# A change to a kernel

A Trainium2 kernel in raw Bass. Each change is traced through the code before it is run; then its result is given, and at the end why.

## The inputs

The reference program's inputs, by name, type and shape:

~~~text
L0_attn_x: float32 [32, 512, 256]
L0_attn_Wq: float32 [256, 256]
L0_attn_bq: float32 [256]
L0_attn_Wk: float32 [256, 256]
L0_attn_bk: float32 [256]
L0_attn_Wv: float32 [256, 256]
L0_attn_bv: float32 [256]
L0_attn_Wo: float32 [256, 256]
L0_attn_bo: float32 [256]
L0_ffn_router_w: float32 [8, 256]
L0_ffn_router_bias: float32 [8]
L0_ffn_sw1: float32 [256, 512]
L0_ffn_sw3: float32 [256, 512]
L0_ffn_sw2: float32 [512, 256]
L0_ffn_ew1: float32 [8, 256, 256]
L0_ffn_ew2: float32 [8, 256, 256]
~~~

## The kernel

This version passes the check below.

~~~python
import concourse.bass as bass
from concourse import mybir
from contextlib import ExitStack
F32 = mybir.dt.float32
F16 = mybir.dt.float16
U32 = mybir.dt.uint32
ACT = mybir.ActivationFunctionType
ALU = mybir.AluOpType
AX = mybir.AxisListType
NB, L, D = 32, 512, 256
H, DH = 16, 16
HS, HR, NE = 512, 256, 8
P = 128
NT = L // P
KT = D // P
MS = HS // P
MR = HR // P
EPS = 1e-5
WS = 64.0
SM = float(DH) ** -0.5
QK0 = 0
WV0 = QK0 + KT * 2 * D
WO0 = WV0 + KT * D
SA0 = WO0 + KT * D
SB0 = SA0 + KT * HS
SD0 = SB0 + KT * HS
EU0 = SD0 + MS * D
ED0 = EU0 + NE * KT * HR
RW0 = ED0 + NE * MR * D
WCOLS = RW0 + KT * NE
NCH = 7
CH = WCOLS // NCH
assert CH * NCH == WCOLS and CH <= 4 * L
NS = H * 2
NQ = 16
KR = 66
FIRST_HALF = (
    ["V0", "V1", "OT3", "D2", "AT0", "AT1", "D3", "WO0", "WO1", "LNO1", "D4", "D5", "LNO2", "D6", "D7", "LNC1",
     "D8", "D9", "LNC2", "D10", "D11", "XT0", "XT1"]
    + [f"D{n}" for n in range(12, 16)] + ["LNF1", "U0", "U1", "LNF2"] + [f"U{n}" for n in range(2, 14)]
    + ["LNA1", "U14", "MT", "U15", "LNA2"] + [f"S{n}" for n in range(2 * MS)]
)
BETWEEN = {1: ["XA0"], 2: ["XA1"], 3: ["RT"], 4: ["Q0"], 5: ["GATE"], 6: ["OT0"], 7: ["Q1"], 8: ["DS0"], 9: ["Q2"],
           10: ["OT1"], 11: ["DS1"], 12: ["Q3"], 13: ["D0"], 14: ["OT2"], 15: ["D1"]}
EARLY = ("DS0", "DS1", "D0", "D1")
SCORES_AT = "21101000110000000000000001110010122222212221000000000000"
def stage_of(item):
    if item[:2] in ("OT",):
        return "c" if item == "OT3" else "b"
    if item[0] == "V" or item == "MT":
        return "b"
    if item in EARLY:
        return "c"
    if item[0] == "D" or item[:3] == "LNF":
        return "d"
    if item[:2] == "XA" or item[0] == "Q" or item[:3] == "LNA":
        return "a"
    return "c"
SHIFT = {"a": 1, "b": 0, "c": -1, "d": -2}
USES_BANK = ("OT", "V", "DS", "AT", "D", "WO", "XT", "U", "S", "MT", "XA", "RT", "Q")
def uses_bank(item):
    return not item.startswith("LN") and item != "GATE"
def first_half():
    done = 0
    for n, item in enumerate(FIRST_HALF):
        upto = done + int(SCORES_AT[n])
        yield range(done, upto), item
        done = upto
    assert done == NS
class Step:
    def __init__(self, i, at, base, per):
        self.i, self.at, self.base, self.per = i, at, base, per
        self.has = {s: 0 <= at + SHIFT[s] < NB for s in SHIFT}
        self.plan, self.used = {}, [0, 0, 0]
        order = [x for _, x in first_half()] + [x for n in range(NQ) for x in BETWEEN.get(n, [])]
        n = 0
        for item in order:
            if uses_bank(item) and self.has[stage_of(item)]:
                self.plan[item] = (n % 3, self.used[n % 3])
                self.used[n % 3] += 1
                n += 1
    def count(self, stage, per, c):
        return self.i * per + (SHIFT[stage] * per + c)
    def first(self, stage):
        return self.at + SHIFT[stage] == 0
    def bank(self, item):
        return self.plan[item][0]
    def nth(self, item):
        bank, nth = self.plan[item]
        n = self.base[bank] + nth + 1
        return n if self.per is None else self.i * self.per[bank] + (n - self.at * self.per[bank])
    def refills(self, item):
        return self.base[self.plan[item][0]] + self.plan[item][1] > 0
def steps():
    base, out = [0, 0, 0], []
    for at in range(-1, NB + 2):
        s = Step(at, at, list(base), None)
        out.append(s)
        base = [b + u for b, u in zip(base, s.used)]
    return out
LOOP = (2, NB - 2)
def walk(eng, body):
    every = steps()
    for s in every:
        if s.at < LOOP[0] or s.at > LOOP[1]:
            body(s)
        elif s.at == LOOP[0]:
            with eng.Fori(LOOP[0], LOOP[1] + 1) as i:
                body(Step(i, s.at, s.base, list(s.used)))
def block_program(nc, x, wall, bqk, rows, tabs, iota, ident, zeros, out):
    ctx = ExitStack()
    with ctx:
        def sb(name, shape, dt):
            return ctx.enter_context(nc.sbuf_tensor(name, shape, dt))
        def sem(name):
            return ctx.enter_context(nc.semaphore(name))
        w_hi = sb("w_hi", [P, WCOLS], F16)
        w_lo = sb("w_lo", [P, WCOLS], F16)
        ident32 = sb("ident32", [P, P], F32)
        ident16 = sb("ident16", [P, P], F16)
        bqk_sb = sb("bqk_sb", [P, 4], F32)
        rows_sb = sb("rows_sb", [P, 2 * D + NE], F32)
        tabs_sb = sb("tabs_sb", [P, 2, L], F32)
        iota_sb = sb("iota_sb", [P, NE], F32)
        minus_half = sb("minus_half", [P, NT], F32)
        bv_b, bo_b, rb_b = rows_sb[:, 0:D], rows_sb[:, D:2 * D], rows_sb[:, 2 * D:]
        xin = sb("xin", [P, NT, D], F32)
        xnT_h = sb("xnT_h", [P, KT, L], F16)
        xnT_l = sb("xnT_l", [P, KT, L], F16)
        rope = sb("rope", [P, 2, L], F32)
        hid = rope
        rot_h = sb("rot_h", [P, 2, 2, L], F16)
        rot_l = sb("rot_l", [P, 2, 2, L], F16)
        qS = sb("qS", [P, H, L], F16)
        kS = sb("kS", [P, H, L], F16)
        vaug = sb("vaug", [P, NT, H, 32], F32)
        negm = sb("negm", [P, NT, H], F32)
        mcols = sb("mcols", [P, NT, 2 * H], F16)
        mrows = sb("mrows", [2 * H, L], F16)
        probs = sb("probs", [P, 2, 4, L], F32)
        oT = sb("oT", [P, 2, L], F32)
        recip = sb("recip", [P, 4, NT * 4], F32)
        tok = sb("tok", [P, NT, D], F32)
        cT_h = sb("cT_h", [P, KT, L], F16)
        cT_l = sb("cT_l", [P, KT, L], F16)
        x1 = sb("x1", [P, NT, D], F32)
        x1old = sb("x1old", [P, NT, D], F32)
        eh_h = sb("eh_h", [P, NE * MR, L], F16)
        eh_l = sb("eh_l", [P, NE * MR, L], F16)
        sh_h = sb("sh_h", [P, MS, L], F16)
        sh_l = sb("sh_l", [P, MS, L], F16)
        y = sb("y", [P, NT, D], F32)
        st6 = sb("st6", [P, 4, NT, 6], F32)
        mv = sb("mv", [P, 4, NT, 2], F32)
        veps = sb("veps", [P, 4, NT], F32)
        rstd = sb("rstd", [P, 4, NT], F32)
        negmean = sb("negmean", [P, 4, NT], F32)
        shift = sb("shift", [P, 4, NT], F32)
        carry = sb("carry", [P, 8], F32)
        gexp = sb("gexp", [P, NT, NE], F32)
        gs = sb("gs", [P, NT, NE], F32)
        gsel = sb("gsel", [P, NT, NE], F32)
        gtop = sb("gtop", [P, NT, NE], F32)
        gidx = sb("gidx", [P, NT, NE], U32)
        gidf = sb("gidf", [P, NT, 2], F32)
        gone = sb("gone", [P, 2, NT, NE], F32)
        gmask = sb("gmask", [P, NT, NE], F32)
        gss = sb("gss", [P, NT, NE], F32)
        gden = sb("gden", [P, 4, NT], F32)
        gtmp = sb("gtmp", [P, 2, NT, NE], F32)
        comb = sb("comb", [P, NT, NE], F32)
        psum = ctx.enter_context(nc.psum_tensor("psum", [P, 8 * L], F32))
        def pair(n):
            return psum[:, (n % 2) * 2 * L:(n % 2 + 1) * 2 * L]
        pv = psum[:, 4 * L:5 * L]
        def bank(n):
            return psum[:, (5 + n) * L:(6 + n) * L]
        w_loaded = [sem("w_loaded0"), sem("w_loaded1")]
        c_loaded = sem("c_loaded")
        c_made = sem("c_made")
        p_made = sem("p_made")
        w_hi_made = sem("w_hi_made")
        w_lo_made = sem("w_lo_made")
        x_loaded = sem("x_loaded")
        xres_loaded = sem("xres_loaded")
        x1_kept = sem("x1_kept")
        rep_done = [sem("rep_done0"), sem("rep_done1")]
        m_loaded = sem("m_loaded")
        stored = sem("stored")
        filled = [sem(f"filled{b}") for b in range(3)]
        emptied = [sem(f"emptied{b}") for b in range(3)]
        scores_full = sem("scores_full")
        scores_max = sem("scores_max")
        scoresT_full = sem("scoresT_full")
        exp_done = sem("exp_done")
        pv_done = sem("pv_done")
        oT_ready = sem("oT_ready")
        m_split = sem("m_split")
        xT_hi = sem("xT_hi")
        cT_hi = sem("cT_hi")
        rope_sum = sem("rope_sum")
        rope_hi = sem("rope_hi")
        rope_lo = sem("rope_lo")
        sh_hi = sem("sh_hi")
        h_lo = sem("h_lo")
        recip_ready = sem("recip_ready")
        ln_step = [sem(f"ln_step{k}") for k in "AOCF"]
        rstd_ready = [sem(f"rstd_ready{k}") for k in "AOCF"]
        applied = [sem(f"applied{k}") for k in "AOCF"]
        x1_ready = sem("x1_ready")
        y_ready = sem("y_ready")
        gate_step = sem("gate_step")
        A_, O_, C_, F_ = range(4)
        REP = 9 * 16
        NLN = 2 * NT + 2
        GST = 25
        block = ctx.enter_context(nc.Block())
        @block.sync
        def _(sp):
            for c in range(NCH):
                if c >= 2:
                    sp.wait_ge(w_lo_made, c - 1)
                sp.dma_start(probs[:, c % 2, :, :].rearrange("p a b -> p (a b)")[:, 0:CH],
                             wall[:, c * CH:(c + 1) * CH]).then_inc(w_loaded[c % 2], 16)
                if c == 1:
                    for dst, src in ((ident32[:, :], ident), (bqk_sb[:, :], bqk), (rows_sb[:, :], rows),
                                     (tabs_sb[:, :, :].rearrange("p a b -> p (a b)"), tabs), (iota_sb[:, :], iota)):
                        sp.dma_start(dst, src).then_inc(c_loaded, 16)
            def seq(ap, s, stage):
                n = s.i + SHIFT[stage]
                n = n if isinstance(n, int) else sp.snap(n)
                return ap[bass.ds(n, 1)].rearrange("o (p t) d -> p (o t) d", t=NT)
            def body(s):
                if s.has["a"]:
                    src = seq(x, s, "a")
                    if not s.first("a"):
                        sp.wait_ge(xT_hi, s.count("a", KT, 0))
                    sp.dma_start(xin[:, :, :], src).then_inc(x_loaded, 16)
                if s.has["d"]:
                    dst = seq(out, s, "d")
                    sp.wait_ge(y_ready, s.count("d", 1, 1))
                    sp.dma_start(dst, y[:, :, :]).then_inc(stored, 16)
                if s.has["c"]:
                    sp.wait_ge(applied[C_], s.count("c", NT, NT))
                    sp.dma_start(x1old[:, :, :], x1[:, :, :]).then_inc(x1_kept, 16)
                if s.has["b"]:
                    src = seq(x, s, "b")
                    if not s.first("b"):
                        sp.wait_ge(x1_kept, s.count("b", 16, 0))
                    sp.dma_start(x1[:, :, :], src).then_inc(xres_loaded, 16)
                    sp.wait_ge(emptied[s.bank("MT")], s.nth("MT"))
                    for r in range(2):
                        sp.dma_start(qS[64 + r:65 + r, :, :], mrows[H * r:H * (r + 1), :]).then_inc(m_loaded, 16)
                if s.has["a"]:
                    for half in range(2):
                        hs = slice(8 * half, 8 * half + 8)
                        if s.has["b"]:
                            sp.wait_ge(scoresT_full, s.count("b", 2 * NQ, NQ * (half + 1)))
                        sp.dma_start(qS[64:66, hs, :], zeros).then_inc(rep_done[half], 16)
                        sp.wait_ge(rope_lo, s.count("a", 4, 2 * half + 2))
                        for r in range(4):
                            sp.dma_start(qS[DH * r:DH * (r + 1), hs, :],
                                         (rot_h, rot_l, rot_h, rot_l)[r][:, 0, half, :]).then_inc(rep_done[half], 16)
                            sp.dma_start(kS[DH * r:DH * (r + 1), hs, :],
                                         (rot_h, rot_h, rot_l, rot_l)[r][:, 1, half, :]).then_inc(rep_done[half], 16)
            walk(sp, body)
            sp.wait_ge(stored, 16 * NB)
        @block.tensor
        def _(pe):
            mm = nc.tensor.matmul
            def three(dst, terms):
                n = 3 * len(terms)
                k = 0
                for lh, ll, rh, rl in terms:
                    for a, b in ((lh, rh), (lh, rl), (ll, rh)):
                        last = mm(dst, a, b, start=(k == 0), stop=(k == n - 1))
                        k += 1
                return last
            def claim(s, item):
                if s.refills(item):
                    pe.wait_ge(emptied[s.bank(item)], s.nth(item) - 1)
                return bank(s.bank(item)), filled[s.bank(item)]
            def features(s, item, w0, width, kts, xh, xl):
                dst, sig = claim(s, item)
                three(dst, [(w_hi[:, w0 + kt * width:w0 + kt * width + P], w_lo[:, w0 + kt * width:w0 + kt * width + P],
                             xh[:, kt, :], xl[:, kt, :]) for kt in range(kts)]).then_inc(sig, 1)
            def tokens(s, item, tp, w0, kts, xh, xl, k0=0):
                dst, sig = claim(s, item)
                for u in range(2):
                    t = 2 * tp + u
                    last = three(dst[:, u * D:(u + 1) * D],
                                 [(xh[:, k0 + k, t * P:(t + 1) * P], xl[:, k0 + k, t * P:(t + 1) * P],
                                   w_hi[:, w0 + k * D:w0 + (k + 1) * D], w_lo[:, w0 + k * D:w0 + (k + 1) * D])
                                  for k in range(kts)])
                last.then_inc(sig, 1)
            def turned(s, item, src):
                dst, sig = claim(s, item)
                for t in range(NT):
                    last = nc.tensor.transpose(dst[:, t * P:(t + 1) * P], src(t), ident32[:, :])
                last.then_inc(sig, 1)
            def scores(s, n):
                h = n // 2
                if n % 16 == 0:
                    pe.wait_ge(rep_done[n // 16], s.count("b", REP, REP))
                if n >= 2:
                    pe.wait_ge(scores_max, s.count("b", NS, n - 1))
                elif not s.first("b"):
                    pe.wait_ge(exp_done, s.count("b", NS, n - 1))
                for u in range(2):
                    q0 = (2 * (n % 2) + u) * P
                    last = mm(pair(n)[:, u * L:(u + 1) * L], qS[0:KR, h, q0:q0 + P], kS[0:KR, h, :],
                              start=True, stop=True)
                last.then_inc(scores_full, 1)
            def scoresT(s, n, p):
                g, kt = n // 4, n % 4
                m = 2 * n + p
                if m == 0:
                    pe.wait_ge(m_loaded, s.count("b", 32, 32))
                if m < 2:
                    pe.wait_ge(scores_max, s.count("b", NS, NS - 1 + m))
                else:
                    pe.wait_ge(exp_done, s.count("b", NS, m - 1))
                for u in range(2):
                    h = 4 * g + 2 * p + u
                    last = mm(pair(m)[:, u * L:(u + 1) * L], kS[0:KR, h, kt * P:(kt + 1) * P], qS[0:KR, h, :],
                              start=True, stop=True)
                last.then_inc(scoresT_full, 1)
            def weighted(s, n):
                g, kt = n // 4, n % 4
                if n == 0:
                    pe.wait_ge(emptied[s.bank("V1")], s.nth("V1"))
                if kt == 0 and not (g == 0 and s.first("b")):
                    pe.wait_ge(oT_ready, s.count("b", 4, g))
                pe.wait_ge(exp_done, s.count("b", NS, 2 * n + 2))
                for j in range(4):
                    last = mm(pv[32 * j:32 * j + 32, :], vaug[:, kt, 4 * g + j, :], probs[:, n % 2, j, :],
                              start=(kt == 0), stop=(kt == 3))
                last.then_inc(pv_done, 1)
            def item_pe(s, item):
                if item[:2] == "OT":
                    g = int(item[2:])
                    pe.wait_ge(oT_ready, s.count(stage_of(item), 4, g + 1))
                    turned(s, item, lambda t: oT[:, g % 2, t * P:(t + 1) * P])
                elif item[:2] == "AT":
                    kt = int(item[2:])
                    pe.wait_ge(emptied[s.bank("OT3")], s.nth("OT3"))
                    turned(s, item, lambda t: tok[:, t, kt * P:(kt + 1) * P])
                elif item[:2] == "XT":
                    kt = int(item[2:])
                    pe.wait_ge(applied[C_], s.count("c", NT, NT))
                    turned(s, item, lambda t: tok[:, t, kt * P:(kt + 1) * P])
                elif item[:2] == "XA":
                    kt = int(item[2:])
                    pe.wait_ge(applied[A_], s.count("a", NT, NT))
                    turned(s, item, lambda t: xin[:, t, kt * P:(kt + 1) * P])
                elif item[0] == "V":
                    tokens(s, item, int(item[1:]), WV0, KT, xnT_h, xnT_l)
                elif item[:2] == "WO":
                    for kt in range(KT):
                        pe.wait_ge(emptied[s.bank(f"AT{kt}")], s.nth(f"AT{kt}"))
                    tokens(s, item, int(item[2:]), WO0, KT, cT_h, cT_l)
                elif item[:2] == "DS":
                    pe.wait_ge(h_lo, s.count("c", NE * MR + MS, NE * MR + MS))
                    tokens(s, item, int(item[2:]), SD0, MS, sh_h, sh_l)
                elif item[0] == "D":
                    e, tp = divmod(int(item[1:]), 2)
                    tokens(s, item, tp, ED0 + e * MR * D, MR, eh_h, eh_l, MR * e)
                elif item[0] == "U":
                    e, m = divmod(int(item[1:]), MR)
                    if item == "U0":
                        for kt in range(KT):
                            pe.wait_ge(emptied[s.bank(f"XT{kt}")], s.nth(f"XT{kt}"))
                    features(s, item, EU0 + e * KT * HR + m * P, HR, KT, cT_h, cT_l)
                elif item[0] == "S":
                    m, ab = divmod(int(item[1:]), 2)
                    features(s, item, (SA0, SB0)[ab] + m * P, HS, KT, cT_h, cT_l)
                elif item[0] == "Q":
                    n = int(item[1:])
                    half, w = divmod(n, 2)
                    if n == 0:
                        for kt in range(KT):
                            pe.wait_ge(emptied[s.bank(f"XA{kt}")], s.nth(f"XA{kt}"))
                    features(s, item, QK0 + w * D + half * P, 2 * D, KT, xnT_h, xnT_l)
                elif item == "RT":
                    dst, sig = claim(s, item)
                    for t in range(NT):
                        ts = slice(t * P, (t + 1) * P)
                        k = 0
                        for kt in range(KT):
                            rw = slice(RW0 + kt * NE, RW0 + (kt + 1) * NE)
                            for a, b in ((cT_h, w_hi), (cT_h, w_lo), (cT_l, w_hi), (cT_l, w_lo)):
                                last = mm(dst[:, t * NE:(t + 1) * NE], a[:, kt, ts], b[:, rw],
                                          start=(k == 0), stop=(k == 4 * KT - 1))
                                k += 1
                    last.then_inc(sig, 1)
                elif item == "MT":
                    dst, sig = claim(s, item)
                    pe.wait_ge(m_split, s.count("b", 2, 2))
                    half = dst[:, 0:L // 2].bitcast(F16)
                    for t in range(NT):
                        last = nc.tensor.transpose(half[0:2 * H, t * P:(t + 1) * P], mcols[:, t, :], ident16[:, :])
                    last.then_inc(sig, 1)
            pe.wait_ge(c_made, 2)
            pe.wait_ge(p_made, 3)
            pe.wait_ge(w_lo_made, NCH)
            def body(s):
                for tiles, item in first_half():
                    if s.has["b"]:
                        for n in tiles:
                            scores(s, n)
                    if s.has[stage_of(item)]:
                        item_pe(s, item)
                for n in range(NQ):
                    if s.has["b"]:
                        for p in range(2):
                            scoresT(s, n, p)
                        if n >= 1:
                            weighted(s, n - 1)
                    for item in BETWEEN.get(n, []):
                        if s.has[stage_of(item)]:
                            item_pe(s, item)
                if s.has["b"]:
                    weighted(s, NQ - 1)
            walk(pe, body)
        @block.scalar
        def _(act):
            A = nc.scalar.activation
            def item_act(s, item):
                if item in ("LNO2", "LNC2", "LNF2"):
                    k = "AOCF".index(item[2])
                    dst, src = {"O": (tok, tok), "C": (tok, x1), "F": (y, y)}[item[2]]
                    act.wait_ge(rstd_ready[k], s.count(stage_of(item), 2, 2))
                    for t in range(NT):
                        A(dst[:, t, :], src[:, t, :], ACT.Identity, scale=rstd[:, k, t:t + 1],
                          bias=shift[:, k, t:t + 1]).then_inc(applied[k], 1)
                if item[:2] in ("AT", "XT", "XA"):
                    kt = int(item[2:])
                    act.wait_ge(filled[s.bank(item)], s.nth(item))
                    src = bank(s.bank(item))
                    if item[:2] == "XA":
                        if s.has["b"]:
                            act.wait_ge(emptied[s.bank("V1")], s.nth("V1"))
                        A(xnT_h[:, kt, :], src, ACT.Identity).then_inc(xT_hi, 1)
                    else:
                        if item[:2] == "XT":
                            act.wait_ge(emptied[s.bank("WO1")], s.nth("WO1"))
                        A(cT_h[:, kt, :], src, ACT.Identity).then_inc(cT_hi, 1)
                elif item[:2] == "DS":
                    tp = int(item[2:])
                    act.wait_ge(filled[s.bank(item)], s.nth(item))
                    src = bank(s.bank(item))
                    if not s.first("c"):
                        act.wait_ge(stored, s.count("c", 16, 0))
                    A(y[:, 2 * tp:2 * tp + 2, :].rearrange("p a b -> p (a b)"), src, ACT.Identity,
                      scale=1.0 / WS).then_inc(emptied[s.bank(item)], 1)
                elif item[0] == "U":
                    n = int(item[1:])
                    act.wait_ge(filled[s.bank(item)], s.nth(item))
                    src = bank(s.bank(item))
                    if n >= 2 or not s.first("c"):
                        act.wait_ge(h_lo, s.count("c", NE * MR + MS, n - 1))
                    if n == 0:
                        act.wait_ge(rope_lo, s.count("b", 4, 4) if s.has["b"] else 4 * NB)
                    A(hid[:, n % 2, :], src, ACT.Gelu, scale=1.0 / WS)
                    A(eh_h[:, n, :], src, ACT.Gelu, scale=1.0 / WS).then_inc(emptied[s.bank(item)], 1)
                elif item[0] == "S":
                    m, ab = divmod(int(item[1:]), 2)
                    if ab == 0:
                        act.wait_ge(filled[s.bank(item)], s.nth(item))
                        src = bank(s.bank(item))
                        act.wait_ge(h_lo, s.count("c", NE * MR + MS, NE * MR + m - 1))
                        A(hid[:, m % 2, :], src, ACT.Silu, scale=1.0 / WS).then_inc(emptied[s.bank(item)], 1)
                elif item == "RT":
                    act.wait_ge(filled[s.bank(item)], s.nth(item))
                    src = bank(s.bank(item))
                    if not s.first("c"):
                        act.wait_ge(gate_step, s.count("c", GST, 0))
                    A(gexp[:, :, :].rearrange("p a b -> p (a b)"), src[:, 0:NT * NE], ACT.Exp,
                      scale=-1.0 / WS).then_inc(emptied[s.bank(item)], 1)
            def exps(s, n, p):
                m = 2 * n + p
                act.wait_ge(scoresT_full, s.count("b", NS, m + 1))
                if p == 0 and (n >= 2 or not s.first("b")):
                    act.wait_ge(pv_done, s.count("b", NQ, n - 1))
                A(probs[:, n % 2, 2 * p:2 * p + 2, :].rearrange("p a b -> p (a b)"), pair(m), ACT.Exp,
                  scale=SM).then_inc(exp_done, 1)
            def group_out(s, g):
                act.wait_ge(pv_done, s.count("b", NQ, 4 * g + 4))
                if g >= 2:
                    act.wait_ge(emptied[s.bank(f"OT{g - 2}")], s.nth(f"OT{g - 2}"))
                elif g == 1 and s.has["c"]:
                    act.wait_ge(emptied[s.bank("OT3")], s.nth("OT3"))
                A(oT[:, g % 2, :], pv, ACT.Identity).then_inc(oT_ready, 1)
            for c in range(NCH):
                act.wait_ge(w_loaded[c % 2], 16 * (c // 2 + 1))
                A(w_hi[:, c * CH:(c + 1) * CH], probs[:, c % 2, :, :].rearrange("p a b -> p (a b)")[:, 0:CH],
                  ACT.Identity, scale=WS).then_inc(w_hi_made, 1)
            def body(s):
                for _, item in first_half():
                    if s.has[stage_of(item)]:
                        item_act(s, item)
                for n in range(NQ):
                    if s.has["b"]:
                        for p in range(2):
                            exps(s, n, p)
                        if n >= 4 and n % 4 == 0:
                            group_out(s, n // 4 - 1)
                    for item in BETWEEN.get(n, []):
                        if s.has[stage_of(item)]:
                            item_act(s, item)
                if s.has["b"]:
                    group_out(s, 3)
            walk(act, body)
        @block.gpsimd
        def _(pool):
            TT = nc.gpsimd.tensor_tensor
            def flat(a):
                return a[:, :, :].rearrange("p a b -> p (a b)")
            nc.gpsimd.memset(vaug[:, :, :, :], 1.0).then_inc(p_made, 1)
            pool.wait_ge(p_made, 1)
            nc.gpsimd.memset(kS[64:66, :, :], 1.0).then_inc(p_made, 1)
            pool.wait_ge(p_made, 2)
            nc.gpsimd.memset(minus_half[:, :], -0.5).then_inc(p_made, 1)
            pool.wait_ge(p_made, 3)
            def item_pool(s, item):
                if item[:2] == "LN" and item[3] == "1":
                    k = "AOCF".index(item[2])
                    pool.wait_ge(ln_step[k], s.count(stage_of(item), NLN, NLN))
                    TT(rstd[:, k, :], veps[:, k, :], minus_half[:, :], ALU.pow).then_inc(rstd_ready[k], 1)
                    pool.wait_ge(rstd_ready[k], s.count(stage_of(item), 2, 1))
                    TT(shift[:, k, :], negmean[:, k, :], rstd[:, k, :], ALU.mult).then_inc(rstd_ready[k], 1)
                elif item == "LNO2":
                    pool.wait_ge(applied[O_], s.count("c", NT, NT))
                    pool.wait_ge(xres_loaded, s.count("c", 16, 16))
                    TT(flat(x1), flat(x1), flat(tok), ALU.add).then_inc(x1_ready, 1)
                elif item == "LNF2":
                    pool.wait_ge(applied[F_], s.count("d", NT, NT))
                    pool.wait_ge(x1_kept, s.count("d", 16, 16))
                    TT(flat(y), flat(y), flat(x1old), ALU.add).then_inc(y_ready, 1)
                elif item[0] == "U":
                    n = int(item[1:])
                    pool.wait_ge(emptied[s.bank(item)], s.nth(item))
                    TT(eh_l[:, n, :], hid[:, n % 2, :], eh_h[:, n, :], ALU.subtract).then_inc(h_lo, 1)
                elif item[0] == "S" and int(item[1:]) % 2:
                    m = int(item[1:]) // 2
                    pool.wait_ge(sh_hi, s.count("c", MS, m + 1))
                    TT(sh_l[:, m, :], hid[:, m % 2, :], sh_h[:, m, :], ALU.subtract).then_inc(h_lo, 1)
            def body(s):
                for _, item in first_half():
                    if s.has[stage_of(item)]:
                        item_pool(s, item)
                for n in range(NQ):
                    for item in BETWEEN.get(n, []):
                        if s.has[stage_of(item)]:
                            item_pool(s, item)
            walk(pool, body)
        @block.vector
        def _(dve):
            V = nc.vector
            def norm_stats(s, k, src):
                st = "acc d".replace(" ", "")[k]
                c = lambda n: s.count(st, NLN, n)
                for t in range(NT):
                    V.bn_stats(st6[:, k, t, :], src[:, t, :]).then_inc(ln_step[k], 1)
                dve.wait_ge(ln_step[k], c(NT))
                V.memset(carry[:, k:k + 1], 0.0)
                for t in range(NT):
                    V.bn_aggr(mv[:, k, t, :], st6[:, k, t, :]).then_inc(ln_step[k], 1)
                dve.wait_ge(ln_step[k], c(2 * NT))
                V.tensor_scalar(negmean[:, k, :], mv[:, k, :, 0], -1.0, None, ALU.mult).then_inc(ln_step[k], 1)
                V.tensor_scalar(veps[:, k, :], mv[:, k, :, 1], EPS, None, ALU.add).then_inc(ln_step[k], 1)
            def norm_apply(s, k, dst, src):
                st = "accd"[k]
                dve.wait_ge(rstd_ready[k], s.count(st, 2, 2))
                for t in range(NT):
                    V.tensor_scalar(dst[:, t, :], src[:, t, :], mv[:, k, t, 0:1], rstd[:, k, t:t + 1],
                                    ALU.subtract, ALU.mult).then_inc(applied[k], 1)
            def gates(s):
                k = [0]
                def step(ins):
                    k[0] += 1
                    ins.then_inc(gate_step, 1)
                    dve.wait_ge(gate_step, s.count("c", GST, k[0]))
                flat = lambda a: a.rearrange("p a b -> p (a b)")
                step(V.tensor_scalar(flat(gss[:, :, :]), flat(gexp[:, :, :]), 1.0, None, ALU.add))
                step(V.reciprocal(flat(gs[:, :, :]), flat(gss[:, :, :])))
                k[0] += 1
                V.tensor_tensor(gsel[:, :, :], gs[:, :, :], rb_b.unsqueeze(1).broadcast_to([P, NT, NE]),
                                ALU.add).then_inc(gate_step, 1)
                dve.wait_ge(gate_step, s.count("c", GST, k[0]))
                V.memset(carry[:, 4:5], 0.0)
                for t in range(NT):
                    k[0] += 1
                    V.max(gtop[:, t, :], gsel[:, t, :]).then_inc(gate_step, 1)
                dve.wait_ge(gate_step, s.count("c", GST, k[0]))
                V.memset(carry[:, 5:6], 0.0)
                for t in range(NT):
                    k[0] += 1
                    V.max_index(gidx[:, t, :], gtop[:, t, :], gsel[:, t, :]).then_inc(gate_step, 1)
                dve.wait_ge(gate_step, s.count("c", GST, k[0]))
                step(V.tensor_copy(gidf[:, :, :], gidx[:, :, 0:2]))
                for c in range(2):
                    k[0] += 1
                    V.tensor_tensor(gone[:, c, :, :], iota_sb[:, :].unsqueeze(1).broadcast_to([P, NT, NE]),
                                    gidf[:, :, c:c + 1].broadcast_to([P, NT, NE]), ALU.is_equal).then_inc(gate_step, 1)
                dve.wait_ge(gate_step, s.count("c", GST, k[0]))
                step(V.tensor_tensor(gmask[:, :, :], gone[:, 0, :, :], gone[:, 1, :, :], ALU.add))
                step(V.tensor_tensor(gss[:, :, :], gmask[:, :, :], gs[:, :, :], ALU.mult))
                step(V.tensor_reduce(gden[:, 0, :], gss[:, :, :], axis=AX.X, op=ALU.add))
                step(V.tensor_scalar(gden[:, 1, :], gden[:, 0, :], 1e-9, 1.0 / WS, ALU.is_gt, ALU.mult))
                step(V.tensor_scalar(gden[:, 2, :], gden[:, 0, :], 1e-9, None, ALU.add))
                step(V.reciprocal(gden[:, 3, :], gden[:, 2, :]))
                step(V.tensor_tensor(gden[:, 3, :], gden[:, 3, :], gden[:, 1, :], ALU.mult))
                step(V.tensor_scalar(gden[:, 2, :], gden[:, 1, :], -0.5, 0.5 / WS, ALU.mult, ALU.add))
                for c, (a, b) in enumerate(((gss, 3), (gmask, 2))):
                    k[0] += 1
                    V.tensor_tensor(gtmp[:, c, :, :], a[:, :, :],
                                    gden[:, b, :].unsqueeze(2).broadcast_to([P, NT, NE]), ALU.mult).then_inc(gate_step, 1)
                dve.wait_ge(gate_step, s.count("c", GST, k[0]))
                step(V.tensor_tensor(comb[:, :, :], gtmp[:, 0, :, :], gtmp[:, 1, :, :], ALU.add))
                assert k[0] == GST, k[0]
            def item_dve(s, item):
                if uses_bank(item):
                    done = emptied[s.bank(item)]
                if item[:2] == "OT":
                    g = int(item[2:])
                    dve.wait_ge(filled[s.bank(item)], s.nth(item))
                    src = bank(s.bank(item))
                    if item == "OT0" and s.has["c"]:
                        dve.wait_ge(emptied[s.bank("XT1")], s.nth("XT1"))
                    stage = stage_of(item)
                    v = src.rearrange("p (a c) -> p a c", c=32)
                    V.reciprocal(recip[:, g, :], v[:, :, DH]).then_inc(recip_ready, 1)
                    dve.wait_ge(recip_ready, s.count(stage, 4, g + 1))
                    V.tensor_tensor(tok[:, :, 64 * g:64 * g + 64].rearrange("p t (j c) -> p t j c", c=DH),
                                    src.rearrange("p (t j c) -> p t j c", t=NT, c=32)[:, :, :, 0:DH],
                                    recip[:, g, :].rearrange("p (t j) -> p t j", t=NT).unsqueeze(3)
                                    .broadcast_to([P, NT, 4, DH]), ALU.mult).then_inc(done, 1)
                elif item[:2] in ("AT", "XT", "XA"):
                    kt = int(item[2:])
                    dve.wait_ge(filled[s.bank(item)], s.nth(item))
                    src = bank(s.bank(item))
                    if item[:2] == "XA":
                        dve.wait_ge(xT_hi, s.count("a", KT, kt + 1))
                        V.tensor_tensor(xnT_l[:, kt, :], src, xnT_h[:, kt, :], ALU.subtract).then_inc(done, 1)
                    else:
                        dve.wait_ge(cT_hi, s.count("c", 2 * KT, kt + 1 + (KT if item[:2] == "XT" else 0)))
                        V.tensor_tensor(cT_l[:, kt, :], src, cT_h[:, kt, :], ALU.subtract).then_inc(done, 1)
                elif item[0] == "V":
                    tp = int(item[1:])
                    dve.wait_ge(filled[s.bank(item)], s.nth(item))
                    src = bank(s.bank(item))
                    if tp == 0 and not s.first("b"):
                        dve.wait_ge(oT_ready, s.count("b", 4, 0))
                    for u in range(2):
                        last = V.scalar_tensor_tensor(vaug[:, 2 * tp + u, :, 0:DH],
                                                      src[:, u * D:(u + 1) * D].rearrange("p (h c) -> p h c", c=DH),
                                                      1.0 / WS, bv_b.rearrange("p (h c) -> p h c", c=DH),
                                                      ALU.mult, ALU.add)
                    last.then_inc(done, 1)
                elif item[:2] == "WO":
                    tp = int(item[2:])
                    dve.wait_ge(filled[s.bank(item)], s.nth(item))
                    src = bank(s.bank(item))
                    for u in range(2):
                        last = V.scalar_tensor_tensor(tok[:, 2 * tp + u, :], src[:, u * D:(u + 1) * D], 1.0 / WS, bo_b,
                                                      ALU.mult, ALU.add)
                    last.then_inc(done, 1)
                elif item == "LNO1":
                    for tp in range(2):
                        dve.wait_ge(emptied[s.bank(f"WO{tp}")], s.nth(f"WO{tp}"))
                    norm_stats(s, O_, tok)
                elif item == "LNC1":
                    dve.wait_ge(x1_ready, s.count("c", 1, 1))
                    norm_stats(s, C_, x1)
                elif item[:2] == "DS":
                    pass
                elif item[0] == "D":
                    n = int(item[1:])
                    e, tp = divmod(n, 2)
                    dve.wait_ge(filled[s.bank(item)], s.nth(item))
                    src = bank(s.bank(item))
                    so_far = f"D{n - 2}" if n >= 2 else f"DS{tp}"
                    if so_far not in EARLY or item in EARLY:
                        dve.wait_ge(emptied[s.bank(so_far)], s.nth(so_far))
                    for u in range(2):
                        t = 2 * tp + u
                        last = V.scalar_tensor_tensor(y[:, t, :], src[:, u * D:(u + 1) * D], comb[:, t, e:e + 1],
                                                      y[:, t, :], ALU.mult, ALU.add)
                    last.then_inc(done, 1)
                elif item == "LNF1":
                    for n in (14, 15):
                        dve.wait_ge(emptied[s.bank(f"D{n}")], s.nth(f"D{n}"))
                    norm_stats(s, F_, y)
                elif item == "LNA1":
                    dve.wait_ge(x_loaded, s.count("a", 16, 16))
                    norm_stats(s, A_, xin)
                elif item == "LNA2":
                    norm_apply(s, A_, xin, xin)
                elif item[0] == "S" and int(item[1:]) % 2:
                    m = int(item[1:]) // 2
                    dve.wait_ge(filled[s.bank(item)], s.nth(item))
                    src = bank(s.bank(item))
                    dve.wait_ge(emptied[s.bank(f"S{2 * m}")], s.nth(f"S{2 * m}"))
                    V.scalar_tensor_tensor(hid[:, m % 2, :], hid[:, m % 2, :], 1.0 / WS, src, ALU.mult,
                                           ALU.mult).then_inc(done, 1)
                    dve.wait_ge(emptied[s.bank(item)], s.nth(item))
                    V.tensor_copy(sh_h[:, m, :], hid[:, m % 2, :]).then_inc(sh_hi, 1)
                elif item[0] == "Q":
                    n = int(item[1:])
                    half, w = divmod(n, 2)
                    dve.wait_ge(filled[s.bank(item)], s.nth(item))
                    src = bank(s.bank(item))
                    if n == 0 and s.has["c"]:
                        dve.wait_ge(h_lo, s.count("c", NE * MR + MS, NE * MR + MS))
                    if n > 0 or not s.first("a"):
                        dve.wait_ge(rope_lo, s.count("a", 4, n))
                    b = slice(2 * w + half, 2 * w + half + 1)
                    V.scalar_tensor_tensor(rope[:, 0, :], src, bqk_sb[:, b], tabs_sb[:, 0, :], ALU.add, ALU.mult)
                    for to, of in ((0, P // 2), (P // 2, 0)):
                        last = V.scalar_tensor_tensor(rope[to:to + P // 2, 1, :], src[of:of + P // 2, :],
                                                      bqk_sb[of:of + P // 2, b], tabs_sb[of:of + P // 2, 1, :],
                                                      ALU.add, ALU.mult)
                    last.then_inc(done, 1)
                    dve.wait_ge(emptied[s.bank(item)], s.nth(item))
                    V.tensor_tensor(rope[:, 0, :], rope[:, 0, :], rope[:, 1, :], ALU.add).then_inc(rope_sum, 1)
                    dve.wait_ge(rope_sum, s.count("a", 4, n + 1))
                    if n == 0 and not s.first("a"):
                        for r in range(2):
                            dve.wait_ge(rep_done[r], s.count("a", REP, 0))
                    V.tensor_copy(rot_h[:, w, half, :], rope[:, 0, :]).then_inc(rope_hi, 1)
                    dve.wait_ge(rope_hi, s.count("a", 4, n + 1))
                    V.tensor_tensor(rot_l[:, w, half, :], rope[:, 0, :], rot_h[:, w, half, :],
                                    ALU.subtract).then_inc(rope_lo, 1)
                elif item == "GATE":
                    dve.wait_ge(emptied[s.bank("RT")], s.nth("RT"))
                    gates(s)
                elif item == "MT":
                    dve.wait_ge(scores_max, s.count("b", NS, NS))
                    V.tensor_copy(mcols[:, :, 0:H], negm[:, :, :]).then_inc(m_split, 1)
                    dve.wait_ge(m_split, s.count("b", 2, 1))
                    V.tensor_tensor(mcols[:, :, H:2 * H], negm[:, :, :], mcols[:, :, 0:H],
                                    ALU.subtract).then_inc(m_split, 1)
                    dve.wait_ge(filled[s.bank(item)], s.nth(item))
                    src = bank(s.bank(item))
                    if not s.first("b"):
                        dve.wait_ge(m_loaded, s.count("b", 32, 0))
                    V.tensor_copy(mrows[:, :], src[:, 0:L // 2].bitcast(F16)[0:2 * H, :]).then_inc(done, 1)
            def maxima(s, n):
                h, qp = divmod(n, 2)
                dve.wait_ge(scores_full, s.count("b", NS, n + 1))
                if n == 0 and not s.first("b"):
                    dve.wait_ge(m_split, s.count("b", 2, 0))
                V.tensor_reduce(negm[:, 2 * qp:2 * qp + 2, h], pair(n).rearrange("p (a b) -> p a b", b=L), axis=AX.X,
                                op=ALU.max, negate=True).then_inc(scores_max, 1)
            dve.wait_ge(c_loaded, 16 * 5)
            V.tensor_copy(ident16[:, :], ident32[:, :]).then_inc(c_made, 1)
            V.tensor_scalar(bqk_sb[:, :], bqk_sb[:, :], WS, None, ALU.mult).then_inc(c_made, 1)
            dve.wait_ge(c_made, 2)
            dve.wait_ge(p_made, 3)
            for c in range(NCH):
                dve.wait_ge(w_hi_made, c + 1)
                cols = slice(c * CH, (c + 1) * CH)
                V.scalar_tensor_tensor(w_lo[:, cols], probs[:, c % 2, :, :].rearrange("p a b -> p (a b)")[:, 0:CH],
                                       WS, w_hi[:, cols], ALU.mult, ALU.subtract).then_inc(w_lo_made, 1)
            def body(s):
                for tiles, item in first_half():
                    if s.has["b"]:
                        for n in tiles:
                            maxima(s, n)
                    if s.has[stage_of(item)]:
                        item_dve(s, item)
                for n in range(NQ):
                    for item in BETWEEN.get(n, []):
                        if s.has[stage_of(item)]:
                            item_dve(s, item)
            walk(dve, body)
_PARAMS = ["x", "wall", "bqk", "rows", "tabs", "iota", "ident", "zeros"]
def kernel(L0_attn_x, L0_attn_Wq, L0_attn_bq, L0_attn_Wk, L0_attn_bk, L0_attn_Wv, L0_attn_bv, L0_attn_Wo, L0_attn_bo,
           L0_ffn_router_w, L0_ffn_router_bias, L0_ffn_sw1, L0_ffn_sw3, L0_ffn_sw2, L0_ffn_ew1, L0_ffn_ew2):
    import numpy as np
    import concourse.bacc as bacc
    from concourse import mybir as mb
    from concourse.bass_utils import run_bass_kernel_spmd
    a = np.asarray
    order = np.array([[[(8 * hf + hh) * DH + j for hh in range(8)] for j in range(DH)] for hf in range(2)]).ravel()
    def rows_on_partitions(w):
        return w.reshape(-1, P, w.shape[-1]).transpose(1, 0, 2).reshape(P, -1)
    qT, kT = a(L0_attn_Wq).T, a(L0_attn_Wk).T
    wqk = np.concatenate([qT[:, order], kT[:, order]], axis=1)
    parts = [wqk, a(L0_attn_Wv).T, a(L0_attn_Wo).T, a(L0_ffn_sw1), a(L0_ffn_sw3), a(L0_ffn_sw2)]
    parts += [a(L0_ffn_ew1)[e] for e in range(NE)] + [a(L0_ffn_ew2)[e] for e in range(NE)] + [a(L0_ffn_router_w).T]
    wall = np.concatenate([rows_on_partitions(w) for w in parts], axis=1)
    bq, bk = a(L0_attn_bq), a(L0_attn_bk)
    bqk = np.stack([b[order].reshape(2, P)[hf] for b in (bq, bk) for hf in range(2)], axis=1)
    rows = np.concatenate([np.broadcast_to(a(r)[None, :], (P, a(r).shape[0]))
                           for r in (L0_attn_bv, L0_attn_bo, L0_ffn_router_bias)], axis=1)
    inv = (np.float32(1.0) / np.power(np.float32(10000.0), np.arange(0, DH, 2, dtype=np.float32) / np.float32(DH)))
    pos = np.array([NT * p + t for t in range(NT) for p in range(P)], np.float32)
    ang = (pos[None, :] * inv[:, None].astype(np.float32)).astype(np.float64)
    j = np.arange(P) // 8
    sign = np.where(j < DH // 2, 1.0, -1.0)[:, None]
    tabs = np.concatenate([np.cos(ang)[j % 8] / WS, sign * np.sin(ang)[j % 8] / WS], axis=1).astype(np.float32)
    iota = np.broadcast_to(np.arange(NE, dtype=np.float32)[None, :], (P, NE))
    ident = np.eye(P, dtype=np.float32)
    zeros = np.zeros((2, 8 * L), np.float16)
    arrays = dict(x=a(L0_attn_x), wall=wall, bqk=bqk, rows=rows, tabs=tabs, iota=iota, ident=ident, zeros=zeros)
    arrays = {k: np.ascontiguousarray(v) for k, v in arrays.items()}
    nc = bacc.Bacc("TRN2", target_bir_lowering=False, num_devices=1)
    args = [nc.dram_tensor(f"{k}_dram", arrays[k].shape, mb.dt.from_np(arrays[k].dtype), kind="ExternalInput").ap()
            for k in _PARAMS]
    args.append(nc.dram_tensor("out_dram", (NB, L, D), mb.dt.float32, kind="ExternalOutput").ap())
    block_program(nc, *args)
    r = run_bass_kernel_spmd(nc, [{f"{k}_dram": v for k, v in arrays.items()}], core_ids=[0])
    return r.results[0]["out_dram"]
~~~

## The check

Each version is built for the chip and then run in the instruction-level simulator with its race detector on. The run must end, and the outputs must be finite and agree with the reference within bounds. A version can fail by a data race, a semaphore race, a deadlock, NaN or inf, wrong values, a read of memory that it has not written, or a refusal by the build. The simulator fills memory that was never written with NaN and refuses most reads of bytes that still belong to an earlier tile.

## Change 1, to the kernel above

~~~diff
--- before.py
+++ after.py
@@ -35,15 +35,15 @@
 NQ = 16
 KR = 66
 FIRST_HALF = (
-    ["V0", "V1", "OT3", "D2", "AT0", "AT1", "D3", "WO0", "WO1", "LNO1", "D4", "D5", "LNO2", "D6", "D7", "LNC1",
-     "D8", "D9", "LNC2", "D10", "D11", "XT0", "XT1"]
-    + [f"D{n}" for n in range(12, 16)] + ["LNF1", "U0", "U1", "LNF2"] + [f"U{n}" for n in range(2, 14)]
-    + ["LNA1", "U14", "MT", "U15", "LNA2"] + [f"S{n}" for n in range(2 * MS)]
+    ["V0", "V1", "OT3", "D2", "D3", "AT0", "AT1", "D4", "D5", "WO0", "WO1", "D6", "LNO1", "LNO2", "D7", "D8", "D9",
+     "D10", "LNC1", "LNC2", "D11", "D12", "XT0", "XT1", "D13", "D14", "D15", "RT", "LNF1", "U0", "U1", "LNF2"]
+    + [f"U{n}" for n in range(2, 15)]
+    + ["LNA1", "U15", "S0", "S1", "MT", "S2", "LNA2", "S3"] + [f"S{n}" for n in range(4, 2 * MS)]
 )
-BETWEEN = {1: ["XA0"], 2: ["XA1"], 3: ["RT"], 4: ["Q0"], 5: ["GATE"], 6: ["OT0"], 7: ["Q1"], 8: ["DS0"], 9: ["Q2"],
-           10: ["OT1"], 11: ["DS1"], 12: ["Q3"], 13: ["D0"], 14: ["OT2"], 15: ["D1"]}
+BETWEEN = {0: ["XA0", "XA1"], 3: ["Q0"], 4: ["GATE"], 5: ["DS0"], 6: ["OT0"], 7: ["Q1"], 8: ["DS1"], 9: ["Q2"],
+           10: ["OT1"], 11: ["D0"], 12: ["Q3"], 13: ["D1"], 14: ["OT2"]}
 EARLY = ("DS0", "DS1", "D0", "D1")
-SCORES_AT = "21101000110000000000000001110010122222212221000000000000"
+SCORES_AT = "211011000101100000000000000100010222221222220000000000000"
 def stage_of(item):
     if item[:2] in ("OT",):
         return "c" if item == "OT3" else "b"
@@ -402,8 +402,11 @@
                     last.then_inc(sig, 1)
             pe.wait_ge(c_made, 2)
             pe.wait_ge(p_made, 3)
-            pe.wait_ge(w_lo_made, NCH)
+            pe.wait_ge(w_lo_made, 1)
+            assert WV0 <= CH
             def body(s):
+                if s.at == 0:
+                    pe.wait_ge(w_lo_made, NCH)
                 for tiles, item in first_half():
                     if s.has["b"]:
                         for n in tiles:
@@ -444,6 +447,8 @@
                     else:
                         if item[:2] == "XT":
                             act.wait_ge(emptied[s.bank("WO1")], s.nth("WO1"))
+                        elif not s.first("c"):
+                            act.wait_ge(h_lo, s.count("c", NE * MR + MS, 0))
                         A(cT_h[:, kt, :], src, ACT.Identity).then_inc(cT_hi, 1)
                 elif item[:2] == "DS":
                     tp = int(item[2:])
~~~

### Trace

1. The diff, hunk by hunk.
   - `FIRST_HALF`: a new order, with "RT" placed after "D15" and before "LNF1"/"U0". This changes the order of the walks of PE, ACT, DVE and Pool and the `plan` of banks 5 to 7 (`filled`, `emptied`).
   - `BETWEEN`: RT is gone, XA0 and XA1 move to slot 0, and Q0, GATE, DS, D0, D1 and OT move.
   - `SCORES_AT`: new positions for the 32 score tiles (pairs 0 and 1 of PSUM, `scores_full`, `scores_max`).
   - PE start: `w_lo_made` is waited to 1, with an assert on WV0 and CH. The full wait to NCH comes at `s.at == 0`.
   - ACT "AT" branch: a new wait on `h_lo` when not `s.first("c")`, before `cT_h` is written.

2. Counts. The new list has 17 + 15 + 13 (U2 to U14) + 8 + 4 = 57 items. The digits, in tens, sum to 7, 2, 1, 14, and the rest 8, giving 32 = NS, so `assert done == NS` holds. The string has 57 digits (40, then 2222, then thirteen zeros), one per item. Every D2 to D15, U0 to U15, S0 to S7, Q0 to Q3 and OT0 to OT3 appears once across the list and `BETWEEN`. Closed.

3. Weights. WCOLS = 1024 + 512 + 512 + 3·1024 + 4096 + 4096 + 16 = 13328, and CH = 1904. WV0 = 1024, so the assert holds. At `at = -1` only stage "a" exists; its Q items read columns 0 to 1023, all in chunk 0. DVE issues `w_lo` of chunk c after `dve.wait_ge(w_hi_made, c + 1)`, so `w_lo_made >= 1` covers both halves of chunk 0. Does an `exps` write to `probs` now overtake the weight staging? `exps` first runs at step 0 after `scoresT_full`, which PE raises only after `pe.wait_ge(w_lo_made, NCH)`. Closed.

4. The new ACT wait. At step at = 2, `s.count("c", 20, 0)` = (2-1)·20 = 20, which is the whole of the previous c stage (16 U and 4 S subtractions). S7's subtraction follows S7's matmuls, the last readers of `cT` in that sequence. RT precedes U0 in PE's order, and matmuls complete in program order as the Trainium skill's TensorE page states. No cycle arises, since those `h_lo` counts belong to the step before. Closed.

5. RT's new place. Its PE branch is `dst, sig = claim(s, item)` followed by matmuls over `cT_h` and `cT_l`. It has no wait of its own on XT. Those bytes are written by ACT, `A(cT_h[:, kt, :], src, ACT.Identity).then_inc(cT_hi, 1)`, and by DVE, `V.tensor_tensor(cT_l[:, kt, :], ...).then_inc(done, 1)`. The explicit wait for both, `pe.wait_ge(emptied[s.bank(f"XT{kt}")], ...)`, stands inside `if item == "U0"`. U0 used to precede RT in PE's order; RT now precedes U0. Question: does anything else order PE's RT after the XT writes?

6. A full step, such as at = 2. The bank users end ... D12, XT0, XT1, D13, D14, D15, RT. Banks rotate by three, so D14 claims XT0's bank and D15 claims XT1's. Each `claim` waits for `emptied` at nth - 1, which is exactly the XT evacuation. DVE's XT operation waited for `cT_hi`, so both halves of `cT` are covered before RT. In full steps the order closes through D14 and D15.

7. Step at = 1. `has` gives a: 2, b: 1, c: 0 all true, and d: -1 false. D2 to D15 are stage "d", so they are left out of the plan and the walk. The users in order are V0 (bank 0), V1 (1), OT3 (2), AT0 (0), AT1 (1), WO0 (2), WO1 (0), XT0 (1), XT1 (2), RT (0). The relative rotation starts at n = 0, as `Step` does. RT's claim therefore waits for WO1's emptying of bank 0, not for XT0 or XT1.

8. WO1's emptying came long before. PE's own XT0 waits `applied[C_]`, which follows LNO1, which waits for WO0 and WO1. So RT's claim is already met when PE issues XT1's transposes.

9. Can the score tile before RT supply the order? The digit at index 27 is 1, and the digits before it sum to 9, so tile 9 comes first on PE. `scores(9)` waits `scores_max >= 32 + 8` at i = 1 (stage b, count i·32 + n - 1). That is maxima 0 to 7 of this step. Maxima 7 and 8 stand at D6 and LNO1, ahead of XT0 in DVE's walk. Maxima 9 stands at RT, after XT1, but is not waited for there. `rep_done` is only waited at n = 0 and 16. No order arises from it.

10. The consequence at step 1. PE issues XT1's transposes, tile 9, then RT's matmuls. ACT needs `filled` from XT1 before it writes `cT_h[:, 1, :]`, and DVE needs `cT_hi` after that before writing `cT_l[:, 1, :]`. RT reads kt = 1 with no wait between. XT0's `cT_l` write is not waited for either. The Trainium skill's overview says the engines are independent and unsynchronised except by semaphores. This is an unordered write against read in SBUF. The old bytes are the attention output written by AT0 and AT1, so they are initialised, and no NaN is needed to expose the fault.

11. Other places, briefly. Steps 2 to 31 have all stages and close by step 6, as does at = 32: there "c" is 31 and "d" is 30. At at = 33 there is no "c", so no RT. The exposure is step 1 alone.

12. MT between S1 and S2: its claim falls on U15's bank, emptied by ACT. All 32 tiles precede it (the last two stand at U13), so `scores_max` can reach NS. S2 waits `h_lo` 16, raised by U15 on Pool earlier. Closed.

13. XA0 and XA1 in slot 0: ACT still waits V1's emptying before writing `xnT_h`, and PE waits `applied[A_]`, produced at LNA2 before S3. Q0 on PE waits both XA evacuations explicitly, and DVE's Q0 waits `h_lo` in full before it writes `rope`, which is `hid`. Closed.

14. GATE at slot 4 waits RT's emptying, `comb` is read by the earlier D items on the same DVE queue, and D0 at slot 11 follows it. D0 waits DS0's emptying through `so_far`, since D0 is in `EARLY`. No cycle was found in these waits.

15. Forecast: the only fault found is RT reading `cT_h` and `cT_l` at step 1 without a wait on XT0 and XT1. It does not depend on timing for being unordered, and the race detector is on. Stale router inputs giving wrong values would be the secondary effect, so a data race is expected first.

Verdict before the run: it fails with a data race (chance of passing: 4 in 100).

### Result

The version failed with a data race.

~~~text
RaceCondition: Single-core race (core 0)
WRITE(cT_h) without proper synchronization with prior op READ(cT_h) which is PE instruction #386, but this WRITE is only synchronized with PE instructions through #378.
Prior Instruction I-778 :  PE Matmult out=[dt.float32@psum_set+2560:[[4096, 128], [1, 8]]] in=[dt.float16@w_lo_set+13312:[[13328, 128], [1, 8]], dt.float16@cT_h_set:[[1024, 128], [1, 128]]] start_tensor_calc=False stop_tensor_calc=False tile_size=(128, 128) tile_position=(0, 0) 
Current Instruction I-4130 : ACT Activation wait:S[emptied0]>=9 out=[dt.float16@cT_h_set:[[1024, 128], [1, 512]]] in=[dt.float32@psum_set+3072:[[4096, 128], [1, 512]], 0, 1, 0] func=ActivationFunctionType.Identity  update:S[cT_hi]++1
~~~

## Trying a fix

Steps 5 to 10 found it. The ACT write of `cT_h` from psum 3072 is XT0 at step 1, its `emptied0>=9` being WO1's emptying. Matmult I-778, into 2560 with `w_lo` column 13312, is RT's second matmul, free to run before that write. RT needs both XT evacuations awaited.

~~~diff
--- before.py
+++ after.py
@@ -383,4 +383,6 @@
                     features(s, item, QK0 + w * D + half * P, 2 * D, KT, xnT_h, xnT_l)
                 elif item == "RT":
+                    for kt in range(KT):
+                        pe.wait_ge(emptied[s.bank(f"XT{kt}")], s.nth(f"XT{kt}"))
                     dst, sig = claim(s, item)
                     for t in range(NT):
~~~

DVE raises each XT `emptied` after `cT_hi`, so the two waits order RT after both halves of `cT` at step 1. Neither evacuation needs RT, so no cycle arises, and in full steps D14 and D15 already implied the waits. Their later increments follow the counted ones through `claim`. The remaining risk is a second fault in the large reorder that this early race hid; the D0 to D2 and D1 to D3 chains were recounted and hold. Chance of passing: 87 in 100.

The patched version passed the check.

The run confirms that the two waits at the head of RT are enough and that the early race hid no second fault; the patched version was not run on a chip. The patch cures the fault and keeps the whole reorder. It gives up only RT's freedom at step 1 to precede the XT evacuations. U0's own XT waits now repeat what RT's ensure.

## Why change 1 failed

The rule, stated in the Trainium skill's overview, is that the engines run in parallel and are ordered only by semaphores. Before the change, U0 stood ahead of RT on PE, and its wait for both XT evacuations protected RT's reads as well. A chip would be harmed: the router could read the attention output left by AT0 and AT1.

The trace in hindsight. Steps 7 to 10 decided it and hold.

Step 1 is false where it says "D0, D1 and OT move": OT0, OT1 and OT2 stay at slots 6, 10 and 14. Nothing later rests on it. Step 11 is false where it says that steps 2 to 31 have all stages: at 31 stage "a" would be sequence 32, outside NB, so only steps 2 to 30 have all four. Its conclusion stands, since "c" and "d" are present at 31 and D14 and D15 still precede RT there. Step 12 is too wide where it puts MT's claim on U15's bank: at step 0 stage "c" is absent, and MT takes bank 2, last emptied by Q3 of the step before. No wait is lost by that, since `claim` still waits for that emptying.

That full steps close through D14 and D15 is arithmetic from the code. The failing run stopped at its first race, and the patched version carries explicit waits in every step with RT, so neither run tests that chain alone. The trace named no second fault, and the passing run of the patched version showed none.

To carry over. When an item moves ahead of the item whose wait also covered its reads, look for the order of its reads again in every kind of pipeline step. The first and last steps need their own trace, because absent stages there change the bank rotation that may supply the order by chance.
